# Transformer layer: multi-head attention and a ternary feed-forward network with residuals

A Trainium2 kernel in raw Bass, and a series of changes to it. Each change is traced through the code, then its result is given.

The kernel runs in stages: weight preparation, a token stage over 16 steps of 512 rows, attention over 32 groups of four heads, and an output projection, with scratch tensors in DRAM between them. In `attention_stage` the sync program loads transposed q and k into four slots and v into two, the tensor engine writes scores to `psS`, the scalar engine writes exponentials into the eight slots of `pr`, and the tensor engine multiplies them by v into `psO`. Row maxima are computed up to two groups ahead: `max_scores` fills `psX`, `maximum` reduces it into one of two halves of `mx`, `negate` reduces that into `nm`, and the result returns as two extra rows of `qT`. Each engine traces the same group sequence, a few groups unrolled around a `Fori` of four groups per trip. Ordering between engines comes from explicit semaphore waits, most of whose counts `lin` and `turn` compute from the group number.

## The inputs

The reference program's inputs, by name, type and shape:

~~~text
L0_attn_x: float32 [8, 1024, 512]
L0_attn_W_qkv: float32 [1536, 512]
L0_attn_W_o: float32 [512, 512]
L0_ffn_w_fc: float32 [2048, 512]
L0_ffn_w_proj: float32 [512, 2048]
~~~

## The kernel

This version passes the check below. Parts that the changes do not touch are left out, as marked.

~~~python
from contextlib import ExitStack
import concourse.bass as bass
from concourse import mybir
F32 = mybir.dt.float32
F32R = mybir.dt.float32r
F16 = mybir.dt.float16
ALU = mybir.AluOpType
ACT = mybir.ActivationFunctionType
AX = mybir.AxisListType
P = 128
B, L, D = 8, 1024, 512
H, DH = 16, 32
F = 4 * D
E3 = 3 * D
CD = D // P
CF = F // P
EPS_LN = 1e-5
EPS_BIT = 1e-6
TOP = 1024.0
QKV_TOP = 8.0
BANK = 512
TT = 512
STEPS = B * L // TT
UNITS1 = CF // 2
THIRDS = E3 // BANK
K_ROWS = 48
V_ROW = 32
AUG_UNIT = 2.0 ** 15
HG = 4
GROUPS = B * H // HG
KT_N = L // P
UNITS = 2 * KT_N
STACK = 3 * DH
AUG = STACK + 2
HEAD = L * DH
POOLED = 6
def lin(g, k, c=0):
    if isinstance(g, int):
        return k * g + c
    r, a, o = g
    return r * (a * k) + (o * k + c)
def shift(g, d):
    return g + d if isinstance(g, int) else (g[0], g[1], g[2] + d)
def wait(eng, sem, value):
    if not isinstance(value, int) or value > 0:
        eng.wait_ge(sem, value)
def weight_stage(nc, W_qkv, W_o, w_fc, w_proj, keep):
    n_w = F * D
    with ExitStack() as ctx:
        sb = lambda name, shape, dt=F32: ctx.enter_context(nc.sbuf_tensor(name, shape, dt))
        sem = lambda name: ctx.enter_context(nc.semaphore(name))
        wqkv = sb("wqkv_rows", [P, 12, D])
        wo = sb("wo_rows", [P, 4, D])
        wfc = sb("wfc_rows", [P, CF, D])
        wproj = sb("wproj_rows", [P, CD, F])
        t1 = sb("ternary_fc_rows", [P, CF, D], F16)
        t2 = sb("ternary_proj_rows", [P, CD, F], F16)
        id32 = keep["id32"]
        id16 = sb("id16", [P, P], F16)
        ones16 = sb("ones16", [P, P], F16)
        part = sb("per_partition", [P, 4])
        total = sb("over_partitions", [P, 4])
        thr = sb("thresholds", [P, 6])
        ps = ctx.enter_context(nc.psum_tensor("weight_psum", [P, 4, BANK], F32))
        ps16 = ctx.enter_context(nc.psum_tensor("weight_psum16", [P, 3, 2 * BANK], F16))
        psw = ctx.enter_context(nc.psum_tensor("colsum_psum", [P, BANK], F32))
        ld = {k: sem(f"loaded_{k}") for k in ("qkv", "fc", "o", "proj")}
        ident, parts, reduced, step = sem("ident"), sem("parts"), sem("reduced"), sem("vector_step")
        proj_part = sem("proj_part")
        scaled = sem("scaled")
        full32, hi_out, free32 = sem("full32"), sem("hi_out"), sem("free32")
        tern, full16, out16 = sem("ternary_ready"), sem("full16"), sem("out16")
        wo_full, wo_out = sem("wo_full"), sem("wo_out")
        cs_full, cs_out = sem("colsum_full"), sem("colsum_out")
        S = keep["scal"]
# ... lines 76 to 78 left out
        def _(sp):
            sp.dma_start(wqkv[:], W_qkv.rearrange("(j p) d -> p j d", p=P)).then_inc(ld["qkv"], 16)
            sp.dma_start(wfc[:], w_fc.rearrange("(j p) d -> p j d", p=P)).then_inc(ld["fc"], 16)
            sp.dma_start(wproj[:], w_proj.rearrange("(j p) f -> p j f", p=P)).then_inc(ld["proj"], 16)
            sp.dma_start(wo[:], W_o.rearrange("(j p) d -> p j d", p=P)).then_inc(ld["o"], 16)
        @block.gpsimd
        def _(pool):
# ... lines 86 to 94 left out
            nc.gpsimd.memset(keep["ones32"][:], 1.0).then_inc(ident, 1)
            for k, op in enumerate((bass.bass_isa.ReduceOp.max, bass.bass_isa.ReduceOp.add, bass.bass_isa.ReduceOp.add)):
                if k < 2:
                    pool.wait_ge(parts, k + 1)
                else:
                    pool.wait_ge(proj_part, 1)
                nc.gpsimd.partition_all_reduce(total[:, k:k + 1], part[:, k:k + 1], P, op).then_inc(reduced, 1)
        @block.vector
        def _(dve):
            count = [0]
            def link(ins):
                count[0] += 1
                ins.then_inc(step, 1)
                dve.wait_ge(step, count[0])
            dve.wait_ge(ld["qkv"], 16)
            nc.vector.tensor_reduce(part[:, 0:1], wqkv[:], axis=AX.XY, op=ALU.max,
                                    apply_absolute_value=True).then_inc(parts, 1)
            dve.wait_ge(reduced, 1)
            link(nc.vector.tensor_scalar(S["unscale"], total[:, 0:1], 1e-30, 1.0 / TOP, ALU.max, ALU.mult))
            nc.vector.reciprocal(S["scale"], S["unscale"]).then_inc(scaled, 1)
            dve.wait_ge(scaled, 1)
# ... lines 116 to 145 left out
            for c in range(CD):
                dve.wait_ge(wo_full, c + 1)
                nc.vector.tensor_scalar(keep["woT"][:, c, :], ps[:, c, :], S["vscale"], None, ALU.mult).then_inc(wo_out, 1)
            dve.wait_ge(cs_full, 1)
            nc.vector.tensor_copy(keep["colsum"][:], psw[:]).then_inc(cs_out, 1)
# ... lines 151 to 198 left out
def token_stage(nc, x, stack_dram, v_dram, yx_dram, keep):
# ... lines 200 to 203 left out
    with ExitStack() as ctx:
        sb = lambda name, shape, dt=F32: ctx.enter_context(nc.sbuf_tensor(name, shape, dt))
        sem = lambda name: ctx.enter_context(nc.semaphore(name))
# ... lines 207 to 224 left out
        psA = ctx.enter_context(nc.psum_tensor("psA", [P, 4, BANK], F32))
        psB = ctx.enter_context(nc.psum_tensor("psB", [P, 2, BANK], F32))
        psC = ctx.enter_context(nc.psum_tensor("psC", [P, 2, BANK], F32))
# ... lines 228 to 240 left out
        S = keep["scal"]
        block = ctx.enter_context(nc.Block())
        last_adds = UNITS1 - 1
        PS = 9
        VS = 6
        def steps(eng, body):
# ... lines 247 to 252 left out
            body(STEPS - 1, 1, False)
        def turn(t, k):
            return k * (t // 2) if isinstance(t, int) else t[0] * k + (t[2] // 2) * k
        def at(t):
            return t if isinstance(t, int) else t[0] * t[1] + t[2]
        def batch(t):
            return t // 2 if isinstance(t, int) else t[0] + t[2] // 2
        @block.sync
        def _(sp):
            sp.dma_start(xs[:, 0], x_v[0]).then_inc(x_loaded[0], 16)
            def body(t, s, has_next):
                if has_next:
                    nxt = shift(t, 1)
                    wait(sp, y_stored[1 - s], turn(nxt, 16))
                    sp.dma_start(xs[:, 1 - s], x_v[at(nxt)]).then_inc(x_loaded[1 - s], 16)
                for i in range(4):
                    sp.wait_ge(b_out, lin(t, 12, 3 * i + 3))
                    rows = P if s == 0 else K_ROWS
                    sp.dma_start(stack_v[batch(t)][s * P:s * P + rows, i, :],
                                 stack[0:rows, i % 2].rearrange("p j k d -> p (j k d)")).then_inc(stack_stored[i % 2], 16)
                    if s == 1:
                        sp.dma_start(v_v[batch(t)][V_ROW:P, i, :], vrow[V_ROW:P, i % 2, :]).then_inc(v_stored[i % 2], 16)
                sp.wait_ge(y_ready, lin(t, 4, 4))
                sp.dma_start(yx_v[at(t)], xs[:, s]).then_inc(y_stored[s], 16)
            steps(sp, body)
            for k in range(2):
                sp.wait_ge(y_stored[k], 16 * STEPS // 2)
                sp.wait_ge(stack_stored[k], 16 * STEPS * 2)
                sp.wait_ge(v_stored[k], 16 * STEPS)
# ... lines 282 to 301 left out
            def body(t, s, has_next):
                for j in range(1, UNITS1):
                    pool.wait_ge(g_ready, lin(t, UNITS1, j + 1))
                    if j == 1:
                        wait(pool, st_full, lin(t, 1))
                    else:
                        pool.wait_ge(g_added, lin(t, last_adds, j - 1))
                    nc.gpsimd.tensor_tensor(gacc[:], g[:, 0, :] if j == 1 else gacc[:], g[:, j % 4, :],
                                            ALU.add).then_inc(g_added, 1)
                    if j == 3 and has_next:
                        norm(shift(t, 1), 1 - s)
                pool.wait_ge(g_added, lin(t, last_adds, last_adds))
                nc.gpsimd.tensor_tensor(gacc[:, 0:BANK], gacc[:, 0:BANK], gacc[:, BANK:2 * BANK], ALU.add).then_inc(g_folded, 1)
                pool.wait_ge(var_ready, lin(t, 1, 1))
                nc.gpsimd.tensor_tensor(st[:, 5, :], st[:, 4, :], keep["powers"][:, 0:4], ALU.pow).then_inc(rs_ready, 1)
# ... lines 317 to 319 left out
        def _(dve):
            def stats(t, s):
                dve.wait_ge(x_loaded[s], turn(t, 16) + 16)
                for i in range(4):
                    last = nc.vector.bn_stats(bn[:, i, :], xs[:, s, i, :])
# ... lines 325 to 363 left out
            def body(t, s, has_next):
                wait(dve, y_full, lin(t, 4))
                for j in range(UNITS1):
                    dve.wait_ge(g_ready, lin(t, UNITS1, j + 1))
                    pair = slice(2 * j, 2 * j + 2)
                    gj = g[:, j % 4, :].rearrange("p (a b) -> p a b", a=2)
                    nc.vector.tensor_scalar(hh[:, pair, :], gj, S["inv1"], None, ALU.mult).then_inc(hh_ready, 1)
                    if j >= 2:
                        add_square(t, j - 1)
                    dve.wait_ge(hh_ready, lin(t, UNITS1, j + 1))
                    nc.vector.scalar_tensor_tensor(hl[:, pair, :], gj, S["inv1"], hh[:, pair, :],
                                                   ALU.mult, ALU.subtract).then_inc(hl_ready, 1)
                    low_qkv(t, s, j)
                    if j == 2 and has_next:
                        stats(shift(t, 1), 1 - s)
                    if j == 5 and has_next:
                        normed(shift(t, 1), 1 - s)
                add_square(t, UNITS1 - 1)
                fold_squares(t)
                for u in range(UNITS1, 12):
                    if u in (8, 10) and has_next:
                        low(shift(t, 1), 1 - s, (u - 8, u - 7))
                    low_qkv(t, s, u)
                k = [0]
                def link(ins):
                    k[0] += 1
                    ins.then_inc(st_step, 1)
                    dve.wait_ge(st_step, lin(t, VS, k[0]))
                dve.wait_ge(st_full, lin(t, 1, 1))
                nc.vector.tensor_scalar(st[:, 0:2, :], psC[:, (s + 4) % 2, 0:8].rearrange("p (a b) -> p a b", a=2),
                                        1.0 / F, None, ALU.mult).then_inc(st_out, 1)
                dve.wait_ge(st_out, lin(t, 1, 1))
                mean, ms, var, var_eps, rs, rv, ratio = (st[:, j, :] for j in (0, 1, 2, 4, 5, 3, 6))
                link(nc.vector.tensor_tensor(var, mean, mean, ALU.mult))
                link(nc.vector.tensor_tensor(var, ms, var, ALU.subtract))
                link(nc.vector.tensor_scalar(var, var, 0.0, None, ALU.max))
                nc.vector.tensor_scalar(var_eps, var, EPS_BIT, None, ALU.add).then_inc(var_ready, 1)
                link(nc.vector.reciprocal(rv, var))
                nc.vector.tensor_scalar(mean, mean, S["ninv1"], None, ALU.mult)
                link(nc.vector.tensor_tensor(ratio, var, rv, ALU.mult))
                dve.wait_ge(rs_ready, lin(t, 1, 1))
                link(nc.vector.scalar_tensor_tensor(st[:, 7, :], rs, S["gamma12"], ratio, ALU.mult, ALU.mult))
                for i in range(4):
                    dve.wait_ge(y_full, lin(t, 4, i + 1))
                    if i:
                        dve.wait_ge(y_ready, lin(t, 4, i))
                    else:
                        wait(dve, y_ready, lin(t, 4))
                    nc.vector.scalar_tensor_tensor(cen, keep["colsum"][:], st[:, 0, i:i + 1],
                                                   psC[:, (s + 5 + i) % 2, :], ALU.mult, ALU.add).then_inc(cen_ready, 1)
                    dve.wait_ge(cen_ready, lin(t, 4, i + 1))
                    nc.vector.scalar_tensor_tensor(xs[:, s, i, :], cen, st[:, 7, i:i + 1], xs[:, s, i, :],
                                                   ALU.mult, ALU.add).then_inc(y_ready, 1)
# ... lines 417 to 421 left out
        def _(act):
# ... lines 423 to 426 left out
            def square(t, j):
                act.wait_ge(g_ready, lin(t, UNITS1, j + 1))
                if j >= 2:
                    act.wait_ge(sq_added, lin(t, last_adds, max(j - 2, 1)))
                else:
                    wait(act, sq_added, lin(t, last_adds))
                nc.scalar.activation(sq[:, j % 2, :], g[:, j % 4, :], ACT.Square).then_inc(sq_ready, 1)
            def evacuate(t, s, u):
# ... lines 435 to 438 left out
                if third == 0:
                    wait(act, stack_stored[i % 2], lin(t, 32, 16 * (i // 2)))
                    if s == 1:
                        wait(act, v_stored[i % 2], turn(t, 32) + 16 * (i // 2))
                act.wait_ge(pool_step, lin(t, PS, PS))
                rows = psB[:, u % 2, :].rearrange("p (j d) -> p j d", d=DH)
# ... lines 445 to 453 left out
            def body(t, s, has_next):
                for j in range(UNITS1):
                    act.wait_ge(a_full, lin(t, UNITS1, j + 1))
                    if j >= 4:
                        act.wait_ge(hl_ready, lin(t, UNITS1, j - 3))
                        act.wait_ge(g_added, lin(t, last_adds, max(j - 4, 1)))
                    else:
                        wait(act, hl_ready, lin(t, UNITS1, j - 3))
                        wait(act, g_added, lin(t, last_adds, j - 3))
                    nc.scalar.activation(g[:, j % 4, :], psA[:, 2 * (j % 2):2 * (j % 2) + 2, :], ACT.Gelu,
                                         scale=S["gamma1"]).then_inc(g_ready, 1)
                    if j:
                        square(t, j - 1)
                    evacuate(t, s, j)
                square(t, UNITS1 - 1)
                for u in range(UNITS1, 12):
                    if u in (8, 10) and has_next:
                        high(shift(t, 1), 1 - s, (u - 8, u - 7))
                    evacuate(t, s, u)
# ... lines 473 to 475 left out
        def _(pe):
            def transposes(t, s, chunks, first=False):
                pe.wait_ge(x2_ready, lin(t, 1, 1))
                for c in chunks:
# ... lines 480 to 496 left out
            def body(t, s, has_next):
                pe.wait_ge(xl_ready, lin(t, 4, 4))
                for j in range(UNITS1):
                    wait(pe, g_ready, lin(t, UNITS1, j - 1))
                    for b in range(2):
                        f = 2 * j + b
                        for c in range(CD):
                            w = keep["t1T"][:, c, f * P:(f + 1) * P]
                            for k, xx in enumerate((xh, xl)):
                                last = nc.tensor.matmul(psA[:, 2 * (j % 2) + b, :], w, xx[:, s, c, :],
                                                        start=(c == 0 and k == 0), stop=(c == CD - 1 and k == 1))
                    last.then_inc(a_full, 1)
                    project_qkv(t, s, j)
                for u in range(UNITS1, 12):
                    if u in (8, 10) and has_next:
                        transposes(shift(t, 1), 1 - s, (u - 8, u - 7))
                    project_qkv(t, s, u)
                pe.wait_ge(g_folded, lin(t, 1, 1))
                pe.wait_ge(sq_folded, lin(t, 1, 1))
                if has_next:
                    pe.wait_ge(xl_ready, lin(t, 4, 8))
                else:
                    pe.wait_ge(cen_ready, lin(t, 4))
                for q, acc in enumerate((gacc, sqacc)):
                    for i in range(4):
                        last = nc.tensor.matmul(psC[:, (s + 4) % 2, 4 * q + i:4 * q + i + 1],
                                                acc[:, i * P:(i + 1) * P], keep["ones32"][:, 0:1], start=True, stop=True)
                last.then_inc(st_full, 1)
                pe.wait_ge(hl_ready, lin(t, UNITS1, UNITS1))
                for i in range(4):
                    if i == 1:
                        pe.wait_ge(st_out, lin(t, 1, 1))
                    elif i >= 2:
                        pe.wait_ge(cen_ready, lin(t, 4, i - 1))
                    for f in range(CF):
                        for k, h in enumerate((hh, hl)):
                            last = nc.tensor.matmul(psC[:, (s + 5 + i) % 2, :], h[:, f, i * P:(i + 1) * P],
                                                    keep["t2T"][:, f, :], start=(f == 0 and k == 0),
                                                    stop=(f == CF - 1 and k == 1))
                    last.then_inc(y_full, 1)
            transposes(0, 0, range(CD), first=True)
            steps(pe, body)
DEN_STEPS = KT_N - POOLED + 1
X_LATE = 13
COLLECT = {5: (1, 1), 13: (0, 0)}
INVERT = {7: (1, 1), 15: (0, 0)}
SPREAD = {7: (1, 1), 15: (0, 0)}
NORMALISE = {2: (1, 0), 9: (1, 1)}
STORE = {3: (1, 0), 10: (1, 1)}
DEN = {2: (1, 1, 0), 3: (1, 1, 1), 4: (1, 1, 2), 10: (0, 0, 0), 11: (0, 0, 1), 12: (0, 0, 2)}
DEN_OUT = {5: (1, 1), 13: (0, 0)}
QK_LOAD = {0: 0, 3: 1, 6: 2, 9: 3}
ONES_LOAD = 12
ROWS_AT = 14
def attention_stage(nc, stack_dram, v_dram, ot_dram, den_dram, keep):
    per_head = 2 * KT_N
    wide = 4 * DH
    flat = stack_dram.rearrange("b t e -> b (t e)")
    v_flat = v_dram.rearrange("b t e -> b (t e)")
    v_first = (2 * H * L) * DH - (L - TT) * E3
    with ExitStack() as ctx:
        sb = lambda name, shape, dt=F32: ctx.enter_context(nc.sbuf_tensor(name, shape, dt))
        sem = lambda name: ctx.enter_context(nc.semaphore(name))
        qT = sb("q_stackT", [P, 4, HG, L], F16)
        kT = sb("k_stackT", [P, 4, HG, L], F16)
        v = sb("v_rows", [P, 2, HG, KT_N, DH])
        pr = sb("probs", [P, 8, HG, BANK])
        acc = sb("probs_sum", [P, 2, HG, BANK])
        oraw = sb("out_raw", [P, 2, BANK])
        den = sb("denominators", [P, BANK])
        few = sb("denominators_once", [P, 2, HG * BANK // P])
        rfew = sb("inverses_once", [P, 2, HG * BANK // P])
        rden = sb("inverse_denominators", [P, 2, BANK])
        on = sb("out_normed", [P, 2, BANK])
        mx = sb("half_maxima", [P, 2, HG, KT_N, 2])
        nm = sb("negated_maxima", [P, HG * KT_N])
        rows = sb("maxima_rows", [HG * KT_N, 2, P], F16)
        ones = sb("unit_rows", [2, HG * L], F16)
        psX = ctx.enter_context(nc.psum_tensor("scores_for_maxima", [P, 2, BANK], F32))
        psS = ctx.enter_context(nc.psum_tensor("scores", [P, 2, 2, BANK], F32))
        psO = ctx.enter_context(nc.psum_tensor("outputs", [P, BANK], F32))
        psM = ctx.enter_context(nc.psum_tensor("misc", [P, BANK], F32))
        qk_loaded = [[sem(f"qk_loaded{k}{h}") for h in range(HG)] for k in range(2)]
        v_loaded = [sem("v_loaded0"), sem("v_loaded1")]
        ones_set, ones_loaded = sem("ones_set"), [sem("ones_loaded0"), sem("ones_loaded1")]
        x_full, max_done, nm_ready = sem("max_scores_full"), sem("max_done"), sem("negated_maxima_ready")
        a_full, high_rows, rows_ready = sem("maxima_transposed"), sem("maxima_rows_hi"), sem("maxima_rows_ready")
        aug_loaded = sem("maxima_loaded")
        s_full, exp_done, pv_done = sem("scores_full"), sem("exp_done"), sem("pv_done")
        added = sem("probs_added")
        den_stored, few_loaded, inverted = sem("den_stored"), sem("few_loaded"), sem("inverted")
        inv_stored, inv_loaded = sem("inverses_stored"), sem("inverses_loaded")
        d_full, d_out, oraw_out, on_ready = sem("den_full"), sem("den_out"), sem("out_raw_ready"), sem("out_normed_ready")
        ot_stored = [sem("ot_stored0"), sem("ot_stored1")]
        block = ctx.enter_context(nc.Block())
        def slot(g, n):
            return g % n if isinstance(g, int) else g[2] % n
        def turn(g, k):
            return k * (g // 2) if isinstance(g, int) else g[0] * (2 * k) + (g[2] // 2) * k
        def at(g):
            return g if isinstance(g, int) else g[0] * g[1] + g[2]
        def batch(g):
            return g // 4 if isinstance(g, int) else g[0] + g[2] // 4
        def groups(eng, body):
            body(-2, range(X_LATE, UNITS))
            body(-1, range(UNITS))
            body(0, range(UNITS))
            body(1, range(UNITS))
            with eng.Fori(0, (GROUPS - 4) // 4) as m:
                for o in range(2, 6):
                    body((m, 4, o), range(UNITS))
            for g in range(GROUPS - 2, GROUPS):
                body(g, range(UNITS))
        def exists(g):
            return not isinstance(g, int) or 0 <= g < GROUPS
        def due(table, g, w):
            if w not in table:
                return None
            back, *rest = table[w]
            owner = shift(g, -back)
            return (owner, *rest) if exists(owner) and exists(g) else None
        def maxima(g, w):
            ahead, first = (1, w + UNITS - X_LATE) if w < X_LATE else (2, w - X_LATE)
            n = shift(g, ahead)
            return [(n, 4 * first + k) for k in range(4)] if exists(n) else [None] * 4
        @block.sync
        def _(sp):
            def load_qk(n, h):
                rows_of = flat[batch(n)]
                wait(sp, s_full, lin(n, 2 * UNITS, -3 * 2 * UNITS))
                for dst, section, begin in ((kT, H * L * wide, 0), (qT, 0, DH)):
                    first = section + (slot(n, 4) * HG + h) * L * wide + begin
                    sp.dma_start_transpose(dst[:, slot(n, 4), h, :],
                                           rows_of[first:first + L * wide].rearrange("(r c) -> r c", c=wide)
                                           ).then_inc(qk_loaded[slot(n, 2)][h], 16)
            def load_ones(n):
                for h in range(HG):
                    sp.wait_ge(qk_loaded[slot(n, 2)][h], turn(n, 32) + 32)
                sp.dma_start(kT[STACK:AUG, slot(n, 4)].rearrange("a h l -> a (h l)"), ones[:]).then_inc(ones_loaded[slot(n, 2)], 16)
            def load_v(n):
                v_rows_of = v_flat[batch(n)]
                wait(sp, pv_done, lin(n, UNITS, 1 - UNITS))
                first = v_first + slot(n, 4) * HG * HEAD
                sp.dma_start(v[:, slot(n, 2)].rearrange("p h i d -> p h (i d)"),
                             v_rows_of[first:first + HG * HEAD].rearrange("(h p x) -> p h x", h=HG, p=P)
                             ).then_inc(v_loaded[slot(n, 2)], 16)
            def load_maxima(n):
                sp.wait_ge(rows_ready, lin(n, 1, 1))
                for a in range(2):
                    sp.dma_start(qT[STACK + a:STACK + a + 1, slot(n, 4)].rearrange("a h (t c) -> a (h t) c", c=P),
                                 rows[:, a, :]).then_inc(aug_loaded, 16)
            def collect(g, hf):
                sp.wait_ge(d_out, lin(g, 2, hf + 1))
                sp.dma_start(den_dram[0][hf], den[0:P:P // HG, :]).then_inc(den_stored, 16)
                sp.wait_ge(den_stored, lin(g, 32, 16 * hf + 16))
                sp.dma_start(few[:, hf, :], den_dram[0][hf].rearrange("h (a x) -> (h a) x", a=P // HG)).then_inc(few_loaded, 16)
            def spread(g, hf):
                sp.wait_ge(inverted, lin(g, 2, hf + 1))
                sp.dma_start(den_dram[1][hf].rearrange("h (a x) -> (h a) x", a=P // HG), rfew[:, hf, :]).then_inc(inv_stored, 16)
                sp.wait_ge(inv_stored, lin(g, 32, 16 * hf + 16))
                for h in range(HG):
                    sp.dma_start(rden[32 * h:32 * h + 32, hf, :],
                                 den_dram[1][hf][h:h + 1, :].to_broadcast([32, BANK])).then_inc(inv_loaded, 16)
            def store_ot(g, hf):
                sp.wait_ge(on_ready, lin(g, 2, hf + 1))
                sp.dma_start(ot_dram[at(g)][hf], on[:, hf, :]).then_inc(ot_stored[hf], 16)
            def body(g, units):
                for w in units:
                    if w in QK_LOAD and exists(shift(g, 2)):
                        load_qk(shift(g, 2), QK_LOAD[w])
                    if w == 2 and exists(shift(g, 1)):
                        load_v(shift(g, 1))
                    if w == ONES_LOAD and exists(shift(g, 2)):
                        load_ones(shift(g, 2))
                    if w == ROWS_AT and exists(shift(g, 1)):
                        load_maxima(shift(g, 1))
                    if due(STORE, g, w):
                        store_ot(*due(STORE, g, w))
                    if due(COLLECT, g, w):
                        collect(*due(COLLECT, g, w))
                    if due(SPREAD, g, w):
                        spread(*due(SPREAD, g, w))
            for h in range(HG):
                load_qk(0, h)
            sp.wait_ge(ones_set, 1)
            load_ones(0)
            groups(sp, body)
            store_ot(GROUPS - 1, 0)
            collect(GROUPS - 1, 1)
            spread(GROUPS - 1, 1)
            store_ot(GROUPS - 1, 1)
            for hf in range(2):
                sp.wait_ge(ot_stored[hf], 16 * GROUPS)
        @block.gpsimd
        def _(pool):
            def add(g, hf, j):
                if j == 1:
                    wait(pool, d_full, lin(g, 2, hf - 1))
                pool.wait_ge(exp_done, lin(g, 2 * UNITS, 2 * (8 * hf + j) + 2))
                if j > 1:
                    pool.wait_ge(added, lin(g, 2 * (POOLED - 1), (POOLED - 1) * hf + j - 1))
                nc.gpsimd.tensor_tensor(acc[:, hf], pr[:, 0] if j == 1 else acc[:, hf], pr[:, j],
                                        ALU.add).then_inc(added, 1)
            def normalise(g, hf):
# ... lines 701 to 704 left out
            def body(g, units):
                for w in units:
                    if exists(g) and 1 <= w % 8 < POOLED:
                        add(g, w // 8, w % 8)
                    if due(NORMALISE, g, w):
                        normalise(*due(NORMALISE, g, w))
            groups(pool, body)
            for hf in range(2):
                normalise(GROUPS - 1, hf)
        @block.scalar
        def _(act):
            def exp(g, w, hp):
                act.wait_ge(s_full, lin(g, 2 * UNITS, 2 * w + hp + 1))
                if hp == 0:
                    j, q = w % 8, w // 8 - 1
                    wait(act, pv_done, lin(g, UNITS, w - 7))
                    if j < POOLED:
                        wait(act, added, lin(g, 2 * (POOLED - 1), (POOLED - 1) * q + max(j, 1)))
                    else:
                        wait(act, d_full, lin(g, 2, q + 1))
                nc.scalar.activation(pr[:, w % 8, 2 * hp:2 * hp + 2, :], psS[:, hp], ACT.Exp,
                                     scale=keep["scal"]["escale"]).then_inc(exp_done, 1)
            def out_raw(g, hf):
                act.wait_ge(pv_done, lin(g, UNITS, 8 * hf + 8))
                wait(act, on_ready, lin(g, 2, hf - 1))
                nc.scalar.copy(oraw[:, hf, :], psO[:]).then_inc(oraw_out, 1)
# ... lines 731 to 734 left out
            def body(g, units):
                if not exists(g):
                    return
                for w in units:
                    exp(g, w, 0)
                    if due(DEN_OUT, g, w):
                        denominators(*due(DEN_OUT, g, w))
                    exp(g, w, 1)
                    if w == 0 and exists(shift(g, -1)):
                        out_raw(shift(g, -1), 1)
                    if w == 8:
                        out_raw(g, 0)
            groups(act, body)
            out_raw(GROUPS - 1, 1)
            denominators(GROUPS - 1, 1)
        @block.vector
        def _(dve):
            def maximum(n, r):
                dve.wait_ge(x_full, lin(n, per_head * HG, r + 1))
                h, t, kh = r // per_head, r % per_head // 2, r % 2
                if r == 0:
                    wait(dve, nm_ready, lin(n, 1, -1))
                nc.vector.tensor_reduce(mx[:, slot(n, 2), h, t, kh:kh + 1], psX[:, r % 2, :], axis=AX.X, op=ALU.max).then_inc(max_done, 1)
            def negate(n):
                dve.wait_ge(max_done, lin(n, per_head * HG, per_head * HG))
                wait(dve, a_full, lin(n, 1))
                nc.vector.tensor_reduce(nm[:], mx[:, slot(n, 2)].rearrange("p h t k -> p (h t) k"), axis=AX.X, op=ALU.max,
                                        negate=True).then_inc(nm_ready, 1)
            def split_rows(n):
                dve.wait_ge(a_full, lin(n, 1, 1))
                wait(dve, aug_loaded, lin(n, 32))
                nc.vector.tensor_scalar(rows[:, 0, :], psM[0:HG * KT_N, 0:P], 1.0 / AUG_UNIT, None, ALU.mult).then_inc(high_rows, 1)
                dve.wait_ge(high_rows, lin(n, 1, 1))
                nc.vector.scalar_tensor_tensor(rows[:, 1, :], psM[0:HG * KT_N, 0:P], 1.0 / AUG_UNIT, rows[:, 0, :],
                                               ALU.mult, ALU.subtract).then_inc(rows_ready, 1)
            def invert(g, hf):
                dve.wait_ge(few_loaded, lin(g, 32, 16 * hf + 16))
                wait(dve, inv_stored, lin(g, 32, 16 * hf - 16))
                nc.vector.reciprocal(rfew[:, hf, :], few[:, hf, :]).then_inc(inverted, 1)
            def body(g, units):
                for w in units:
                    for k, x in enumerate(maxima(g, w)):
                        if x:
                            maximum(*x)
                        if k == 0 and w == X_LATE and exists(shift(g, 1)):
                            negate(shift(g, 1))
                        if k == 0 and due(INVERT, g, w):
                            invert(*due(INVERT, g, w))
                        if k == 1 and w == ROWS_AT and exists(shift(g, 1)):
                            split_rows(shift(g, 1))
            nc.vector.memset(ones[:], AUG_UNIT).then_inc(ones_set, 1)
            groups(dve, body)
            invert(GROUPS - 1, 1)
        @block.tensor
        def _(pe):
            def scores(g, w, hp):
                hf, i = divmod(w, KT_N)
                wait(pe, exp_done, lin(g, 2 * UNITS, 2 * w + hp - 1))
                if w == 0 and hp == 0:
                    pe.wait_ge(aug_loaded, lin(g, 32, 32))
                    pe.wait_ge(ones_loaded[slot(g, 2)], turn(g, 16) + 16)
                for k in range(2):
                    h = 2 * hp + k
                    last = nc.tensor.matmul(psS[:, hp, k, :], kT[0:AUG, slot(g, 4), h, i:L:KT_N],
                                            qT[0:AUG, slot(g, 4), h, hf * BANK:(hf + 1) * BANK], start=True, stop=True)
                last.then_inc(s_full, 1)
            def outputs(g, w):
                hf, i = divmod(w, KT_N)
                pe.wait_ge(exp_done, lin(g, 2 * UNITS, 2 * w + 2))
                if w == 0:
                    pe.wait_ge(v_loaded[slot(g, 2)], turn(g, 16) + 16)
                if i == 0:
                    wait(pe, oraw_out, lin(g, 2, hf))
                for h in range(HG):
                    last = nc.tensor.matmul(psO[32 * h:32 * h + 32, :], v[:, slot(g, 2), h, i, :], pr[:, w % 8, h, :],
                                            start=(i == 0), stop=(i == KT_N - 1))
                last.then_inc(pv_done, 1)
            def max_scores(n, r):
                h, t, kh = r // per_head, r % per_head // 2, r % 2
                if r % per_head == 0:
                    pe.wait_ge(qk_loaded[slot(n, 2)][h], turn(n, 32) + 32)
                wait(pe, max_done, lin(n, per_head * HG, r - 1))
                nc.tensor.matmul(psX[:, r % 2, :], qT[0:STACK, slot(n, 4), h, t * P:(t + 1) * P],
                                 kT[0:STACK, slot(n, 4), h, kh * BANK:(kh + 1) * BANK], start=True, stop=True).then_inc(x_full, 1)
            def maxima_rows(g):
                n = shift(g, 1)
                pe.wait_ge(nm_ready, lin(n, 1, 1))
                if exists(g):
                    pe.wait_ge(d_out, lin(g, 2, 1))
                nc.tensor.transpose(psM[0:HG * KT_N, 0:P], nm[:], keep["id32"][:]).then_inc(a_full, 1)
            def denominators(g, hf, k):
                if k == 0:
                    pe.wait_ge(exp_done, lin(g, 2 * UNITS, UNITS * (hf + 1)))
                    if hf == 0:
                        wait(pe, d_out, lin(g, 2))
                    elif isinstance(g, int) and g == GROUPS - 1:
                        pe.wait_ge(d_out, lin(g, 2, 1))
                    else:
                        pe.wait_ge(rows_ready, lin(g, 1, 2))
                part = pr[:, POOLED + k] if k < DEN_STEPS - 1 else acc[:, hf]
                if k == DEN_STEPS - 1:
                    pe.wait_ge(added, lin(g, 2 * (POOLED - 1), (POOLED - 1) * (hf + 1)))
# ... lines 837 to 841 left out
            def body(g, units):
                for w in units:
                    x = maxima(g, w)
                    prev = (g, w - 1) if w else (shift(g, -1), UNITS - 1)
                    if exists(g):
                        scores(g, w, 0)
                    if x[0]:
                        max_scores(*x[0])
                    if exists(g):
                        scores(g, w, 1)
                    if x[1]:
                        max_scores(*x[1])
                    if due(DEN, g, w):
                        denominators(*due(DEN, g, w))
                    if w == ROWS_AT and exists(shift(g, 1)):
                        maxima_rows(g)
                    if x[2]:
                        max_scores(*x[2])
                    if exists(g) and exists(prev[0]):
                        outputs(*prev)
                    if x[3]:
                        max_scores(*x[3])
# ... lines 864 to 867 left out
def output_stage(nc, ot_dram, yx_dram, out, keep):
# ... lines 869 to 871 left out
    with ExitStack() as ctx:
        sb = lambda name, shape, dt=F32: ctx.enter_context(nc.sbuf_tensor(name, shape, dt))
        sem = lambda name: ctx.enter_context(nc.semaphore(name))
# ... lines 875 to 880 left out
        ps = ctx.enter_context(nc.psum_tensor("projected", [P, 4, BANK], F32))
# ... lines 882 to 888 left out
        def _(sp):
            def load(b, f):
                sp.dma_start(ot[:, f], ot_v[b][f]).then_inc(loaded[f], 16)
                sp.dma_start(y[:, f], yx_v[b][f]).then_inc(y_loaded[f], 16)
            load(0, 0)
            load(0, 1)
            with sp.Fori(1, B) as b:
                for f in range(2):
                    sp.wait_ge(summed, b * 8 + (4 * f - 4))
                    sp.dma_start(out_v[b - 1][f], y[:, f]).then_inc(stored[f], 16)
                    sp.dma_start(ot[:, f], ot_v[b][f]).then_inc(loaded[f], 16)
                    sp.wait_ge(stored[f], b * 16)
                    sp.dma_start(y[:, f], yx_v[b][f]).then_inc(y_loaded[f], 16)
            for f in range(2):
                sp.wait_ge(summed, 8 * B - 4 + 4 * f)
                sp.dma_start(out_v[B - 1][f], y[:, f]).then_inc(stored[f], 16)
            for f in range(2):
                sp.wait_ge(stored[f], 16 * B)
        @block.scalar
        def _(act):
            def body(b):
                for f in range(2):
                    act.wait_ge(loaded[f], lin(b, 16, 16))
                    wait(act, full, lin(b, 8, 4 * f - 4))
                    nc.scalar.copy(oth[:, f], ot[:, f]).then_inc(hi_ready, 1)
            nc.scalar.copy(wh[:], keep["woT"][:]).then_inc(w_ready, 1)
            body(0)
            with act.Fori(1, B) as b:
                body((b, 1, 0))
        @block.gpsimd
        def _(pool):
            def body(b):
                for f in range(2):
                    pool.wait_ge(hi_ready, lin(b, 2, f + 1))
                    nc.gpsimd.tensor_tensor(otl[:, f], ot[:, f], oth[:, f].bitcast(F32), ALU.subtract).then_inc(lo_ready, 1)
            body(0)
            with pool.Fori(1, B) as b:
                body((b, 1, 0))
        @block.tensor
        def _(pe):
            def body(b):
                for f in range(2):
                    pe.wait_ge(lo_ready, lin(b, 2, f + 1))
                    for i in range(4):
                        wait(pe, summed, lin(b, 8, 4 * f + i - 3))
                        terms = [(oo, ww, c) for c in range(CD) for oo, ww in ((oth, wh), (oth, wl), (otl, wh))]
                        for k, (oo, ww, c) in enumerate(terms):
                            last = nc.tensor.matmul(ps[:, i, :], oo[:, f, c, i * P:(i + 1) * P], ww[:, c, :],
                                                    start=(k == 0), stop=(k == len(terms) - 1))
                        last.then_inc(full, 1)
            pe.wait_ge(w_ready, 2)
            body(0)
            with pe.Fori(1, B) as b:
                body((b, 1, 0))
        @block.vector
        def _(dve):
            dve.wait_ge(w_ready, 1)
            nc.vector.tensor_tensor(wl[:], keep["woT"][:], wh[:].bitcast(F32), ALU.subtract).then_inc(w_ready, 1)
            with dve.Fori(0, B) as b:
                for f in range(2):
                    dve.wait_ge(y_loaded[f], b * 16 + 16)
                    for i in range(4):
                        dve.wait_ge(full, b * 8 + (4 * f + i + 1))
                        nc.vector.tensor_tensor(y[:, f, i, :], ps[:, i, :], y[:, f, i, :], ALU.add).then_inc(summed, 1)
def build(nc, x, W_qkv, W_o, w_fc, w_proj, out):
    stack_dram = nc.dram_tensor("stack_scratch", (B, TT + 4 * K_ROWS, 4 * E3), F16).ap()
    v_dram = nc.dram_tensor("v_scratch", (B, TT, E3), F32).ap()
    yx_dram = nc.dram_tensor("x_plus_ffn_scratch", (B * L, D), F32).ap()
    ot_dram = nc.dram_tensor("attention_scratch", (GROUPS, 2, P, BANK), F32).ap()
    den_dram = nc.dram_tensor("denominators_scratch", (2, 2, HG, BANK), F32).ap()
    with ExitStack() as ctx:
        sb = lambda name, shape, dt=F32: ctx.enter_context(nc.sbuf_tensor(name, shape, dt))
# ... lines 961 to 967 left out
        with ExitStack() as weights:
            wsb = lambda name, shape, dt: weights.enter_context(nc.sbuf_tensor(name, shape, dt))
# ... lines 970 to 978 left out
_INS = ["L0_attn_x", "L0_attn_W_qkv", "L0_attn_W_o", "L0_ffn_w_fc", "L0_ffn_w_proj"]
def kernel(**inputs):
# ... lines 981 to 985 left out
    for name in _INS:
        a = np.ascontiguousarray(inputs[name])
        arrays[f"in_{name}"] = a
        args.append(nc.dram_tensor(f"in_{name}", a.shape, mybir.dt.from_np(a.dtype), kind="ExternalInput").ap())
    out = nc.dram_tensor("out_0", (B, L, D), F32, kind="ExternalOutput").ap()
# ... lines 991 to 994 left out
~~~

## The check

Each version is built for the chip and then run in the instruction-level simulator with its race detector on. The run must end, and the outputs must be finite and agree with the reference within bounds. A version can fail by a data race (a PSUM bank conflict among them), a semaphore race, a deadlock, NaN or inf, wrong values, a read of memory that it has not written, or a refusal by the build. The simulator fills memory that was never written with NaN and refuses most reads of bytes that still belong to an earlier tile.

## Change 1, to the kernel above

~~~diff
--- before.py
+++ after.py
@@ -568,7 +568,7 @@
         rfew = sb("inverses_once", [P, 2, HG * BANK // P])
         rden = sb("inverse_denominators", [P, 2, BANK])
         on = sb("out_normed", [P, 2, BANK])
-        mx = sb("half_maxima", [P, 2, HG, KT_N, 2])
+        mx = sb("half_maxima", [P, HG, KT_N, 2])
         nm = sb("negated_maxima", [P, HG * KT_N])
         rows = sb("maxima_rows", [HG * KT_N, 2, P], F16)
         ones = sb("unit_rows", [2, HG * L], F16)
@@ -576,9 +576,9 @@
         psS = ctx.enter_context(nc.psum_tensor("scores", [P, 2, 2, BANK], F32))
         psO = ctx.enter_context(nc.psum_tensor("outputs", [P, BANK], F32))
         psM = ctx.enter_context(nc.psum_tensor("misc", [P, BANK], F32))
-        qk_loaded = [[sem(f"qk_loaded{k}{h}") for h in range(HG)] for k in range(2)]
+        qk_loaded = [sem(f"qk_loaded{h}") for h in range(HG)]
         v_loaded = [sem("v_loaded0"), sem("v_loaded1")]
-        ones_set, ones_loaded = sem("ones_set"), [sem("ones_loaded0"), sem("ones_loaded1")]
+        ones_set, ones_loaded = sem("ones_set"), sem("ones_loaded")
         x_full, max_done, nm_ready = sem("max_scores_full"), sem("max_done"), sem("negated_maxima_ready")
         a_full, high_rows, rows_ready = sem("maxima_transposed"), sem("maxima_rows_hi"), sem("maxima_rows_ready")
         aug_loaded = sem("maxima_loaded")
@@ -601,11 +601,10 @@
             body(-2, range(X_LATE, UNITS))
             body(-1, range(UNITS))
             body(0, range(UNITS))
-            body(1, range(UNITS))
             with eng.Fori(0, (GROUPS - 4) // 4) as m:
-                for o in range(2, 6):
+                for o in range(1, 5):
                     body((m, 4, o), range(UNITS))
-            for g in range(GROUPS - 2, GROUPS):
+            for g in range(GROUPS - 3, GROUPS):
                 body(g, range(UNITS))
         def exists(g):
             return not isinstance(g, int) or 0 <= g < GROUPS
@@ -622,23 +621,21 @@
         @block.sync
         def _(sp):
             def load_qk(n, h):
-                rows_of = flat[batch(n)]
                 wait(sp, s_full, lin(n, 2 * UNITS, -3 * 2 * UNITS))
                 for dst, section, begin in ((kT, H * L * wide, 0), (qT, 0, DH)):
                     first = section + (slot(n, 4) * HG + h) * L * wide + begin
                     sp.dma_start_transpose(dst[:, slot(n, 4), h, :],
-                                           rows_of[first:first + L * wide].rearrange("(r c) -> r c", c=wide)
-                                           ).then_inc(qk_loaded[slot(n, 2)][h], 16)
+                                           flat[batch(n)][first:first + L * wide].rearrange("(r c) -> r c", c=wide)
+                                           ).then_inc(qk_loaded[h], 16)
             def load_ones(n):
                 for h in range(HG):
-                    sp.wait_ge(qk_loaded[slot(n, 2)][h], turn(n, 32) + 32)
-                sp.dma_start(kT[STACK:AUG, slot(n, 4)].rearrange("a h l -> a (h l)"), ones[:]).then_inc(ones_loaded[slot(n, 2)], 16)
+                    sp.wait_ge(qk_loaded[h], lin(n, 32, 32))
+                sp.dma_start(kT[STACK:AUG, slot(n, 4)].rearrange("a h l -> a (h l)"), ones[:]).then_inc(ones_loaded, 16)
             def load_v(n):
-                v_rows_of = v_flat[batch(n)]
-                wait(sp, pv_done, lin(n, UNITS, 1 - UNITS))
+                wait(sp, pv_done, lin(n, UNITS, -UNITS))
                 first = v_first + slot(n, 4) * HG * HEAD
                 sp.dma_start(v[:, slot(n, 2)].rearrange("p h i d -> p h (i d)"),
-                             v_rows_of[first:first + HG * HEAD].rearrange("(h p x) -> p h x", h=HG, p=P)
+                             v_flat[batch(n)][first:first + HG * HEAD].rearrange("(h p x) -> p h x", h=HG, p=P)
                              ).then_inc(v_loaded[slot(n, 2)], 16)
             def load_maxima(n):
                 sp.wait_ge(rows_ready, lin(n, 1, 1))
@@ -752,13 +749,11 @@
             def maximum(n, r):
                 dve.wait_ge(x_full, lin(n, per_head * HG, r + 1))
                 h, t, kh = r // per_head, r % per_head // 2, r % 2
-                if r == 0:
-                    wait(dve, nm_ready, lin(n, 1, -1))
-                nc.vector.tensor_reduce(mx[:, slot(n, 2), h, t, kh:kh + 1], psX[:, r % 2, :], axis=AX.X, op=ALU.max).then_inc(max_done, 1)
+                nc.vector.tensor_reduce(mx[:, h, t, kh:kh + 1], psX[:, r % 2, :], axis=AX.X, op=ALU.max).then_inc(max_done, 1)
             def negate(n):
                 dve.wait_ge(max_done, lin(n, per_head * HG, per_head * HG))
                 wait(dve, a_full, lin(n, 1))
-                nc.vector.tensor_reduce(nm[:], mx[:, slot(n, 2)].rearrange("p h t k -> p (h t) k"), axis=AX.X, op=ALU.max,
+                nc.vector.tensor_reduce(nm[:], mx[:].rearrange("p h t k -> p (h t) k"), axis=AX.X, op=ALU.max,
                                         negate=True).then_inc(nm_ready, 1)
             def split_rows(n):
                 dve.wait_ge(a_full, lin(n, 1, 1))
@@ -776,8 +771,8 @@
                     for k, x in enumerate(maxima(g, w)):
                         if x:
                             maximum(*x)
-                        if k == 0 and w == X_LATE and exists(shift(g, 1)):
-                            negate(shift(g, 1))
+                            if x[1] == per_head * HG - 1:
+                                negate(x[0])
                         if k == 0 and due(INVERT, g, w):
                             invert(*due(INVERT, g, w))
                         if k == 1 and w == ROWS_AT and exists(shift(g, 1)):
@@ -792,7 +787,7 @@
                 wait(pe, exp_done, lin(g, 2 * UNITS, 2 * w + hp - 1))
                 if w == 0 and hp == 0:
                     pe.wait_ge(aug_loaded, lin(g, 32, 32))
-                    pe.wait_ge(ones_loaded[slot(g, 2)], turn(g, 16) + 16)
+                    pe.wait_ge(ones_loaded, lin(g, 16, 16))
                 for k in range(2):
                     h = 2 * hp + k
                     last = nc.tensor.matmul(psS[:, hp, k, :], kT[0:AUG, slot(g, 4), h, i:L:KT_N],
@@ -812,7 +807,7 @@
             def max_scores(n, r):
                 h, t, kh = r // per_head, r % per_head // 2, r % 2
                 if r % per_head == 0:
-                    pe.wait_ge(qk_loaded[slot(n, 2)][h], turn(n, 32) + 32)
+                    pe.wait_ge(qk_loaded[h], lin(n, 32, 32))
                 wait(pe, max_done, lin(n, per_head * HG, r - 1))
                 nc.tensor.matmul(psX[:, r % 2, :], qT[0:STACK, slot(n, 4), h, t * P:(t + 1) * P],
                                  kT[0:STACK, slot(n, 4), h, kh * BANK:(kh + 1) * BANK], start=True, stop=True).then_inc(x_full, 1)
~~~

The change gives mx one buffer, makes qk_loaded and ones_loaded single-slot, loosens load_v's wait, calls negate after a group's last maximum, drops maximum's nm_ready wait and starts the Fori at group 1. Two things are to be checked: whether each ones_loaded increment is observed before the next load_ones is issued, and whether negate's read of mx is ordered before the next group's maximum overwrites it.

`load_ones` adds 16 to `ones_loaded` per group. Sync issues `load_ones(0)` before `groups(sp, body)` and `load_ones(1)` at unit 12 of `body(-1)`, waiting between them only on `qk_loaded[h]`. The tensor engine's wait for 16 stands in `body(0)`, so two transfers share one semaphore unobserved, and the Trainium skill's DMA page says the later one's increments can then fill the count. The wait that it can mislead is reached second: in `scores` the wait on `aug_loaded` comes first, and it needs `split_rows(0)` at Vector unit 14 of `body(-1)`.

At unit 12 of `body(-1)` the Vector engine issues `maximum(0, 63)`, then `negate(0)`, which reads all 64 columns of `mx`. Next, at unit 13, `maximum(1, 0)` writes the first of them. It waits only for `x_full` at 65, and that matmul waits for `max_done` at 63. `negate` raises only `nm_ready`, so nothing orders its read before this write.

On a chip the FIFO Vector queue streams 512 scores before that one result, so the data would likely survive; the race detector requires a wait.

Verdict: it fails with a data race.

Result: the version failed with a data race.

~~~text
RaceCondition: Single-core race (core 0)
WRITE(half_maxima) without proper synchronization with prior op READ(half_maxima) which is DVE instruction #1223, but this WRITE is only synchronized with DVE instructions through #1222.
Prior Instruction I-8578 : DVE TensorReduce wait:S[max_done]>=64 out=[dt.float32@negated_maxima_set:[[32, 128], [1, 32]]] in=[dt.float32@half_maxima_set:[[64, 128], [2, 32], [1, 2]]] op=AluOpType.max axis=AxisListType.X negate=True  update:S[negated_maxima_ready]++1
Current Instruction I-8580 : DVE TensorReduce wait:S[max_scores_full]>=65 out=[dt.float32@half_maxima_set:[[64, 128], [1, 1]]] in=[dt.float32@scores_for_maxima_set:[[1024, 128], [1, 512]]] op=AluOpType.max axis=AxisListType.X  update:S[max_done]++1
~~~

## Change 2, to the kernel above

~~~diff
--- before.py
+++ after.py
@@ -601,11 +601,10 @@
             body(-2, range(X_LATE, UNITS))
             body(-1, range(UNITS))
             body(0, range(UNITS))
-            body(1, range(UNITS))
             with eng.Fori(0, (GROUPS - 4) // 4) as m:
-                for o in range(2, 6):
+                for o in range(1, 5):
                     body((m, 4, o), range(UNITS))
-            for g in range(GROUPS - 2, GROUPS):
+            for g in range(GROUPS - 3, GROUPS):
                 body(g, range(UNITS))
         def exists(g):
             return not isinstance(g, int) or 0 <= g < GROUPS
@@ -622,23 +621,22 @@
         @block.sync
         def _(sp):
             def load_qk(n, h):
-                rows_of = flat[batch(n)]
                 wait(sp, s_full, lin(n, 2 * UNITS, -3 * 2 * UNITS))
                 for dst, section, begin in ((kT, H * L * wide, 0), (qT, 0, DH)):
                     first = section + (slot(n, 4) * HG + h) * L * wide + begin
                     sp.dma_start_transpose(dst[:, slot(n, 4), h, :],
-                                           rows_of[first:first + L * wide].rearrange("(r c) -> r c", c=wide)
+                                           flat[batch(n)][first:first + L * wide].rearrange("(r c) -> r c", c=wide)
                                            ).then_inc(qk_loaded[slot(n, 2)][h], 16)
             def load_ones(n):
                 for h in range(HG):
                     sp.wait_ge(qk_loaded[slot(n, 2)][h], turn(n, 32) + 32)
+                wait(sp, s_full, lin(n, 2 * UNITS, -2 * 2 * UNITS + 1) if exists(shift(n, -2)) else 0)
                 sp.dma_start(kT[STACK:AUG, slot(n, 4)].rearrange("a h l -> a (h l)"), ones[:]).then_inc(ones_loaded[slot(n, 2)], 16)
             def load_v(n):
-                v_rows_of = v_flat[batch(n)]
-                wait(sp, pv_done, lin(n, UNITS, 1 - UNITS))
+                wait(sp, pv_done, lin(n, UNITS, -UNITS))
                 first = v_first + slot(n, 4) * HG * HEAD
                 sp.dma_start(v[:, slot(n, 2)].rearrange("p h i d -> p h (i d)"),
-                             v_rows_of[first:first + HG * HEAD].rearrange("(h p x) -> p h x", h=HG, p=P)
+                             v_flat[batch(n)][first:first + HG * HEAD].rearrange("(h p x) -> p h x", h=HG, p=P)
                              ).then_inc(v_loaded[slot(n, 2)], 16)
             def load_maxima(n):
                 sp.wait_ge(rows_ready, lin(n, 1, 1))
@@ -776,8 +774,8 @@
                     for k, x in enumerate(maxima(g, w)):
                         if x:
                             maximum(*x)
-                        if k == 0 and w == X_LATE and exists(shift(g, 1)):
-                            negate(shift(g, 1))
+                            if x[1] == per_head * HG - 1:
+                                negate(x[0])
                         if k == 0 and due(INVERT, g, w):
                             invert(*due(INVERT, g, w))
                         if k == 1 and w == ROWS_AT and exists(shift(g, 1)):
~~~

The change starts the Fori at group 1, adds an s_full wait to load_ones, lowers load_v's pv_done count by one, and calls negate right after a group's last maximum. Two things are to be checked: whether load_ones issues only after the previous increment of ones_loaded[slot(n, 2)] has been observed, and whether load_v's pv_done count covers the last read of the v slot being overwritten.

`load_ones(n)` increments `ones_loaded[slot(n, 2)]`, last incremented by `load_ones(n - 2)`. The new count is 32n - 63, that is 32(n - 2) + 1: the first `s_full` increment of group n - 2. The tensor engine reaches it only after `pe.wait_ge(ones_loaded[slot(g, 2)], turn(g, 16) + 16)` for that group, so the earlier increment has been observed. Groups 0 and 1 have no predecessor and wait for 0. The scores awaited need `load_maxima(n - 2)`, issued one body earlier, so no circle forms.

`load_v(n)` overwrites slot n % 2, last read by group n - 2. `outputs` increments `pv_done` 16 times per group, on the last of four matmuls, which complete in program order. The count 16n - 16 is the final increment of group n - 2, so it covers every read.

`negate(n)` now follows `maximum(n, 63)` and reads `mx[:, slot(n, 2)]`. `maximum(n + 1, 0)` writes the other half, after `nm_ready` reaches n, when `negate(n - 1)` has finished reading it. The loop covers groups 1 to 28, the tail 29 to 31, and on the first trip no printed register count is negative: the least is 0, as for `load_qk` of group 3 at 96 - 96.

Verdict: it passes the check.

Result: the version passed the check.

## Change 3, to the kernel above

~~~diff
--- before.py
+++ after.py
@@ -601,11 +601,10 @@
             body(-2, range(X_LATE, UNITS))
             body(-1, range(UNITS))
             body(0, range(UNITS))
-            body(1, range(UNITS))
             with eng.Fori(0, (GROUPS - 4) // 4) as m:
-                for o in range(2, 6):
+                for o in range(1, 5):
                     body((m, 4, o), range(UNITS))
-            for g in range(GROUPS - 2, GROUPS):
+            for g in range(GROUPS - 3, GROUPS):
                 body(g, range(UNITS))
         def exists(g):
             return not isinstance(g, int) or 0 <= g < GROUPS
~~~

The change moves group 1 from a separate body call into the Fori, whose offsets become 1 to 4, and unrolls group 29 after the loop. Two things are to be checked: whether slot, turn, batch, at and lin name the right group for these offsets and their shifts, and whether waits that become register-valued for group 1 and its neighbours hold the right counts.

`GROUPS` is 8 * 16 // 4 = 32, so the `Fori` makes 7 trips. Groups 4m + o with o from 1 to 4 cover 1 to 28, and `range(GROUPS - 3, GROUPS)` adds 29 to 31. Shifts of -1 to +2 give o from 0 to 6 and groups 0 to 30, so `exists` rightly accepts every tuple. `slot` takes o modulo 2 or 4, both divisors of 4; `batch` gives m + o // 4, `turn` 2km + k(o // 2), `at` 4m + o and `lin` 4mk + ok + c. Each equals the integer form for group 4m + o.

`wait` drops an integer of 0 or less but always emits a register value, so no count may be negative. On the first trip `load_qk` of group 3 waits for 96 - 96 = 0, `out_raw` of group 0's second half for `on_ready` at 0, and `invert` of that half for `inv_stored` at 0. The other printed ones are positive: `load_v` of group 2 asks for 17, `exp` of group 1 for `pv_done` at 9 and `added` at 6, `add` for `d_full` at 1. These are the counts that the integer form gives, so the ordering holds.

Verdict: it passes the check.

Result: the version passed the check.
